# A change to a kernel

A Trainium2 kernel in raw Bass. Each change is traced through the code before it is run; then its result is given, and at the end why.

## The inputs

From the reference program:

~~~python
kernel_name = 'mk_gnn_ffn_d2_gnn_r8_3bb911'
~~~

The reference program's inputs, by name, type and shape:

~~~text
x: float32 [12500, 256]
src: int32 [212500]
dst: int32 [212500]
edge_weight: float32 [212500]
L0_gnn_W1: float32 [256, 64]
L0_gnn_b1: float32 [64]
L0_gnn_W2: float32 [64, 32]
L0_gnn_b2: float32 [32]
L0_gnn_Wd1: float32 [32, 64]
L0_gnn_bd1: float32 [64]
L0_gnn_Wd2: float32 [64, 256]
L0_gnn_bd2: float32 [256]
L0_ffn_sW1: float32 [256, 256]
L0_ffn_sb1: float32 [256]
L0_ffn_sW2: float32 [256, 128]
L0_ffn_sb2: float32 [128]
L0_ffn_sW3: float32 [128, 256]
L0_ffn_sb3: float32 [256]
L0_ffn_eW1: float32 [4, 256, 128]
L0_ffn_eb1: float32 [4, 128]
L0_ffn_eW2: float32 [4, 128, 64]
L0_ffn_eb2: float32 [4, 64]
L0_ffn_eW3: float32 [4, 64, 256]
L0_ffn_eb3: float32 [4, 256]
L0_ffn_gW: float32 [256, 4]
L0_ffn_gb: float32 [4]
L1_gnn_W: float32 [256, 256]
L1_gnn_attn_l: float32 [8, 32]
L1_gnn_attn_r: float32 [8, 32]
L1_ffn_attention_mask: float32 [8, 1, 1, 512]
L1_ffn_wr: float32 [256, 1]
L1_ffn_br: float32 [1]
L1_ffn_w1: float32 [256, 1024]
L1_ffn_b1: float32 [1024]
L1_ffn_w2: float32 [1024, 256]
L1_ffn_b2: float32 [256]
~~~

## The kernel

This version passes the check below. Parts that the changes do not touch are left out, as marked.

~~~python
import numpy as np
import concourse.bass as bass
from concourse import mybir
from contextlib import ExitStack
F32, BF16, I32 = mybir.dt.float32, mybir.dt.bfloat16, mybir.dt.int32
ALU, ACT, AX = mybir.AluOpType, mybir.ActivationFunctionType, mybir.AxisListType
P = 128
N, D = 12500, 256
E = 212500
TILES = -(-E // P)
TB = -(-TILES // P)
GW = 4
WIN = -(-N // P)
GROUPS = -(-WIN // GW)
W = GROUPS * GW
NP = W * P
SECT = 8
UNROLL = 4 * SECT
BLOCKS = -(-(TILES + WIN - 1) // UNROLL)
STEPS = BLOCKS * UNROLL
QUAD = 4
WBITS = 7
assert W <= 1 << WBITS
SLOTS = 1 << WBITS
LANES = 64
SB = -(-STEPS // P)
SP = SB * P
assert (STEPS - 1) - (TILES - 1) < W
LEAST = GW - 1
GATHERS = -(-(STEPS - LEAST * (GROUPS - 1)) // SECT) * SECT
assert (TILES - 1) + W == STEPS and SLOTS >= LEAST * GROUPS + 2 * SECT and SLOTS % LANES == 0
QUADS = STEPS // QUAD
# ... lines 33 to 38 stand in the diff
HID = 4 * D
TOP = N // 2 - 1
PICKED = -(-TOP // P)
RN = D + 1
RW = HEADS * (HD + 1) + HEADS
EPS = 1e-5
FAR = 1 << 20
NEG = -1e38
ds = bass.ds
class Own:
    def __init__(self, eng, sem):
        self.eng, self.sem, self.base, self.k = eng, sem, 0, 0
    def did(self, ins):
        ins.then_inc(self.sem, 1)
        self.k += 1
    def wait(self, back=0):
        self.eng.wait_ge(self.sem, self.base + self.k - back)
    def then(self, ins):
        self.did(ins)
        self.wait()
    def start(self):
        return self.base + self.k
    def turn(self, start, it, per):
        self.base, self.k = start + it * per, 0
# ... lines 63 to 65 left out
def over_groups(eng, body):
    with eng.Fori(0, GROUPS // 2) as gg:
        for h in range(2):
            body(gg * 2 + h, h)
    body(GROUPS - 1, 0)
# ... lines 71 to 78 left out
class Phase:
# ... lines 80 to 88 left out
    def sb(self, name, shape, dt=F32):
        return self.stack.enter_context(self.nc.sbuf_tensor(f"{self.name}_{name}", shape, dt))
    def ps(self, name, shape, dt=F32):
        return self.stack.enter_context(self.nc.psum_tensor(f"{self.name}_{name}", shape, dt))
    def sem(self, name):
        self.sems.append(self.nc.alloc_semaphore(f"{self.name}_{name}"))
        return self.sems[-1]
    def block(self):
        return self.stack.enter_context(self.nc.Block())
def bcast(ap, dims):
    return ap.to_broadcast(dims)
def constants(nc, K):
    with Phase(nc, "const") as ph:
        made, fixed = ph.sem("made"), ph.sem("fixed")
        tmp = ph.sb("tmp", [P, P])
        block = ph.block()
        @block.gpsimd
        def _(pool):
            pool.memset(K.ident[:, :], 0.0).then_inc(made, 1)
            pool.iota(K.iota[:, :], [[1, P]], base=0, channel_multiplier=0,
                      allow_small_or_imprecise_dtypes=True).then_inc(made, 1)
            pool.iota(K.real[:, :], [[P, W]], base=0, channel_multiplier=1,
                      allow_small_or_imprecise_dtypes=True).then_inc(made, 1)
            pool.iota(K.ncol[:, :], [[1, 1]], base=0, channel_multiplier=-1,
                      allow_small_or_imprecise_dtypes=True).then_inc(made, 1)
            pool.wait_ge(made, 4)
            pool.affine_select(out=K.ident[:, :], in_=K.ident[:, :], compare_op=ALU.not_equal, fill=1.0, base=0,
                               pattern=[[-1, P]], channel_multiplier=1).then_inc(made, 1)
        @block.vector
        def _(dve):
            dve.memset(K.ones[:, :], 1.0)
            dve.memset(K.onesb[:, :], 1.0)
            dve.memset(K.eps[:, :], EPS)
            dve.wait_ge(made, 5)
            dve.tensor_copy(K.iotab[:, :], K.iota[:, :])
            dve.tensor_scalar(K.real[:, :], K.real[:, :], float(N), None, ALU.is_lt)
def schedule(nc, K, src, dst, ew):
    G = GROUPS
    with Phase(nc, "sch") as ph:
# ... lines 128 to 140 left out
        first, until, jump, gat, gat_until, tile_jump, back_jump, number = (
            ph.sb(x, [G, 1]) for x in ("first", "until", "jump", "gat", "gat_until", "tile_jump", "back_jump", "number"))
# ... lines 143 to 163 left out
        padded, loaded = ph.sem("padded"), ph.sem("loaded")
        iotas, chain = ph.sem("iotas"), ph.sem("chain")
        et_ready, et_stored = ph.sem("et_ready"), ph.sem("et_stored")
        cmp_done, row_done, col_done = ph.sem("cmp_done"), ph.sem("row_done"), ph.sem("col_done")
        tile_ready, gathered = ph.sem("tile_ready"), ph.sem("gathered")
# ... lines 169 to 175 left out
        block = ph.block()
# ... lines 177 to 375 left out
        def _(act):
            for i in range(SB):
                act.wait_ge(tp_done, i + 1)
                src_t = tp[i % 3][:, :].rearrange("p (a s) -> p a s", a=3)
                act.activation(K.edges[:, :, i * P:(i + 1) * P], src_t[:, 0:2, :], ACT.Copy)
                act.activation(K.ew[:, i * P:(i + 1) * P], src_t[:, 2, :], ACT.Copy).then_inc(tp_free, 1)
            for k, bs in enumerate(thirds):
                act.wait_ge(src_turned, k + 1)
                act.activation(K.srct[:, bs[0] * P:(bs[-1] + 1) * P], tp[k % 3][:, 0:len(bs) * P], ACT.Copy
                               ).then_inc(src_kept, 1)
def gate(eng, token):
    eng.sem_inc(token, 1)
# ... lines 388 to 401 left out
def first_table(nc, K, x, w1):
    LO, HI, CHUNK, BLK = 4, 32, 64, 4
    PARTS, SLOTS_X, CHUNKS, LAG, EARLY = 3, 4, 5, 2, 3
# ... lines 405 to 411 left out
    PER = P * BLK // CHUNK
# ... lines 413 to 421 left out
    with Phase(nc, "t1") as ph:
        wt = ph.sb("wt", [P, 2, CH1])
# ... lines 424 to 443 left out
        pm = [ph.ps(f"pm{i}", [P, GW, CH1]) for i in range(2)]
# ... lines 445 to 452 left out
        block = ph.block()
        @block.sync
        def _(sp):
            def rows(g):
                slot = g % SLOTS_X
# ... lines 458 to 479 left out
            table = K.t1.rearrange("(w p) c -> p w c", p=P)
# ... lines 481 to 487 left out
        def _(pool):
            pool.memset(blank[:, :], 0.0).then_inc(blanked, 1)
            pool.wait_ge(normed, last - SLOTS_X + 1)
            pool.memset(xg[last % SLOTS_X][:, :, :], 0.0).then_inc(zeroed, 1)
        @block.vector
        def _(dve):
# ... lines 494 to 522 left out
            def stats(g):
                slot = g % SLOTS_X
# ... lines 525 to 567 left out
        def _(pe):
            def sums(u):
# ... lines 570 to 622 left out
            pe.wait_ge(evicted, GROUPS)
# ... lines 624 to 629 left out
        def _(act):
# ... lines 631 to 635 left out
            def sums_kept(u):
                n = steps_in_set(u)
                half_sets = CHUNK // n // 2
                for half in range(2):
                    use, at = use_of(u, half), first_set(u) + half * half_sets
                    act.wait_ge(pd_done, use + 1)
                    sums = pd[use % 2][:, 0:half_sets * n * PARTS * LO].rearrange("q (j k a) -> q j k a", k=n,
# ... lines 643 to 649 left out
            def turn_kept(c):
# ... lines 651 to 653 left out
                act.activation(partT[:, c, 0:n, :, :].rearrange("p k x l -> p l (k x)"), turned_part[:, :, 0:n * HI],
                               ACT.Copy).then_inc(pd_free, 1)
            def columns(g):
                act.wait_ge(turned, g + 1)
                if g >= 2:
                    act.wait_ge(mm_done, g - 1)
                act.activation(xt[g % 2][:, :, :], px[g % 2][:, :, :], ACT.Copy).then_inc(kept, 1)
            def evict(g):
                act.wait_ge(mm_done, g + 1)
                act.activation(K.acc1[:, windows(g), :], pm[g % 2][:, :, :], ACT.Copy).then_inc(evicted, 1)
            ordered_by_set(placeq, K.edges[:, 1, :]).then_inc(ordered, 1)
# ... lines 665 to 667 left out
            for g in range(GROUPS):
# ... lines 669 to 680 left out
                if g >= 2:
                    act.wait_ge(turned, g - 1)
                for i in range(GW):
                    w = g * GW + i
                    ins = act.activation(xn[g % 2][:, i, :], xg[g % SLOTS_X][:, i, :], ACT.Identity,
                                         bias=K.nmr[:, w:w + 1], scale=K.rs[:, w:w + 1])
# ... lines 687 to 696 left out
def gather_rows(pool, K, rows, table, gathered, arrived, mm_done, taken):
    counted = [arrived_by(q * QUAD + QUAD - 1) for q in range(QUADS)]
    for j in range(0, GATHERS, SECT):
        free = j + SECT - SLOTS + LEAST * GROUPS
        if free > 0:
            pool.wait_ge(mm_done, free)
        if j >= LANES:
            pool.wait_ge(arrived, 1 + next(q for q in range(QUADS) if counted[q] >= j + SECT - LANES))
        pool.sem_inc(taken, 1)
        for k in range(j, j + SECT):
            pool.indirect_dma_start(out=rows[:, k % SLOTS, :], out_offset=None, in_=table,
                                    in_offset=bass.IndirectOffsetOnAxis(ap=K.srct[:, k:k + 1], axis=0)
                                    ).then_inc(gathered[k % LANES], 16)
def rows_arrived(sp, q, gathered, arrived):
    for k in range(arrived_by(q * QUAD - 1) if q else 0, arrived_by(q * QUAD + QUAD - 1)):
        sp.wait_ge(gathered[k % LANES], 16 * (k // LANES + 1))
    sp.sem_inc(arrived, 1)
def unpack(nc, word, top):
    return [nc.s_assert_within((word >> (WBITS * i)) & ((1 << WBITS) - 1), 0, top,
                               skip_runtime_bounds_check_because="seven bits of the word")
            for i in range(QUAD)]
def quad_windows(eng, K, quad):
    return unpack(eng.bass, eng.value_load(K.wpack[0:1, ds(quad, 1)]), W - 1)
# ... lines 720 to 737 stand in the diff
            def ones_of(section, half, lap):
                act.wait_ge(stored[half], lap * 16 + 16)
                for k in range(SECT):
                    ins = act.activation(hot[:, half, k, :], K.iota[:, :], ACT.Abs,
                                         bias=K.edges[:, 1, ds(section * SECT + k, 1)], scale=-1.0)
                ins.then_inc(apart, 1)
                act.wait_ge(apart, section + 1)
                act.activation(hot[:, half, :, :], hot[:, half, :, :], ACT.Relu, bias=K.ones[:, 0:1], scale=-1.0
                               ).then_inc(made, 1)
# ... lines 747 to 764 stand in the diff
                rows_arrived(sp, q, gathered, arrived)
                sp.wait_ge(sel_ready, q + 1)
                sp.dma_start(K.selw[q], sel[:, q % RING * QUAD:(q % RING + 1) * QUAD, :].rearrange("p i n -> p (i n)")
                             ).then_inc(sel_stored[q % RING], 16)
            for q in range(RING):
# ... lines 770 to 883 stand in the diff
    R = L1 + 1 + PAIRS
    BANKS, PARTS = 3, 3
    G5 = NE + 1
    ROWS = PARTS * PARTS * G5
    WC, H1 = D + 2 * HEADS, HD + 1
    C = CH2
    with Phase(nc, "nod") as ph:
        rows = ph.sb("rows", [P, SLOTS, C])
        sel = ph.sb("sel", [P, RING * QUAD, P])
        dw1, db1 = ph.sb("dw1", [P, GW, CH1]), ph.sb("db1", [CH1, 1])
        dw2, db2 = ph.sb("dw2", [P, D]), ph.sb("db2", [P, 1])
        u = ph.sb("u", [P, GW, CH2])
# ... lines 896 to 930 left out
        at = ph.sb("at", [P, 2, D])
        pr = ph.sb("pr", [P, 2, D])
        ft = ph.sb("ft", [P, GW, RW])
        pm = [ph.ps(f"pm{i}", [P, QUAD, C]) for i in range(2)]
        px = ph.ps("px", [P, 2, GW * P])
        big = ph.ps("big", [P, GW, 512])
        po = big[:, 1:3, :].rearrange("p b (h c) -> p (b h) c", c=D)
        ring = [big[:, i, :] for i in (1, 2, 0)]
        pd = big[0:CH1, 0, :]
        pt, pg = big[:, 3, 0:P], big[:, 3, :]
        gathered = [ph.sem(f"gathered{k}") for k in range(LANES)]
        sel_loaded = [ph.sem(f"sel_loaded{q}") for q in range(RING)]
        (taken, mm_done, added, arrived, loaded, zeroed, prepared, spread_set, parted, stacked, chain, passed) = (
            ph.sem(x) for x in ("taken mm_done added arrived loaded zeroed prepared spread_set parted stacked chain "
                                "passed").split())
        (scaled, latent_turned, z_kept, d_done, d_kept, o_done, sig_done, x_loaded, x_stored, settled, rooted, ready,
         normed, turned, xt_kept) = (
            ph.sem(x) for x in ("scaled latent_turned z_kept d_done d_kept o_done sig_done x_loaded x_stored settled "
                                "rooted ready normed turned xt_kept").split())
        (ring_done, ring_kept, lg_done, shifted, exped, gated, exped2, weighed, g5_done, g5t_kept, gb_done, e2t_kept,
         out_done, f_done, f_kept, f_stored) = (
            ph.sem(x) for x in ("ring_done ring_kept lg_done shifted exped gated exped2 weighed g5_done g5t_kept "
# ... lines 953 to 968 stand in the diff
        @block.sync
        def _(sp):
            def selections(q):
                sp.dma_start(sel[:, q % RING * QUAD:(q % RING + 1) * QUAD, :].rearrange("p i n -> p (i n)"), K.selw[q]
                             ).then_inc(sel_loaded[q % RING], 16)
            def put(t, src_):
                sp.dma_start(t, src_).then_inc(loaded, 16)
            for q in range(RING - 1):
                selections(q)
            for i in range(GW):
                put(db2[i * CH2:(i + 1) * CH2, :], a["L0_gnn_b2"].unsqueeze(1))
            put(db1[:, :], a["L0_gnn_bd1"].unsqueeze(1))
            put(dw2[0:CH1, :], a["L0_gnn_Wd2"])
# ... lines 982 to 987 left out
            put(gb[:, :], a["L0_ffn_gb"].unsqueeze(0).to_broadcast([P, NE]))
# ... lines 989 to 1003 left out
            for q in range(QUADS):
                rows_arrived(sp, q, gathered, arrived)
                if q + RING - 1 < QUADS:
                    if q > 0:
                        sp.wait_ge(mm_done, q * QUAD)
                    selections(q + RING - 1)
        @block.tensor
        def _(pe):
            mm = nc.tensor.matmul
            def products(q, at_, lap, n):
                for i in range(n):
                    bank, slot = (at_ + i) % 2, (at_ + i) % RING
                    slots = quad_slots(pe, K, q + i)
                    pe.wait_ge(arrived, q + i + 1)
                    pe.wait_ge(sel_loaded[slot], lap * (16 * TURN_QUADS // RING) + 16 * ((at_ + i) // RING + 1))
                    if not isinstance(q, int) or q + i > 1:
                        pe.wait_ge(added, q * QUAD + i * QUAD)
                    for k in range(QUAD):
                        ins = mm(pm[bank][:, k, :], sel[:, slot * QUAD + k, :],
                                 rows[:, ds(slots[k], 1), :].rearrange("p a c -> p (a c)"), start=True, stop=True)
                    ins.then_inc(mm_done, QUAD)
            def latent(n):
                pe.wait_ge(f_kept, n + 1)
                pe.wait_ge(scaled, n + 1)
                nc.tensor.transpose(pt, u[:, :, :].rearrange("p w c -> p (w c)"), K.ident[:, :]).then_inc(latent_turned, 1)
# ... lines 1029 to 1048 left out
            def first(n, m):
                pe.wait_ge(ring_kept, n * R + m + 1)
                for k in range(2):
                    wt = sw1[:, k, m * P:(m + 1) * P] if m < 2 else ew1[:, m - 2, k, :]
# ... lines 1053 to 1096 left out
                ins.then_inc(f_done, 1)
            products(0, 0, 0, FIRST[0])
            pe.wait_ge(parted, 1)
            at_row = lambda j: place[:, j, :, :, :].rearrange("e j k f -> e (j k f)")
            for j in range(PARTS):
                mm(po[0:ROWS, 0, :], at_row(j), b3p[:, j, :], start=(j == 0), stop=(j == PARTS - 1))
# ... lines 1103 to 1109 stand in the diff
                    m = min(m, more - done)
                    products(q + done, at_ + done, lap, m)
                    done += m
                sums(2)
                latent(n)
                sums(1)
                widen(n)
                sums(1)
                decoded(n)
                sums(3)
                rows_turned(n, 0)
                sums(1)
                logits(n)
                for m in range(3):
                    first(n, m)
                sums(1)
                for m in range(3, L1):
                    first(n, m)
                sums(1)
# ... lines 1129 to 1142 left out
        def _(act):
            def row_block(g):
                return K.xd[rows_of_group(g), :].rearrange("(w p) c -> p w c", p=P)
            def normal_rows(n, half):
                act.wait_ge(ready, n * 2 + (half + 1))
                for i in range(GW):
                    ins = act.activation(xn[:, i, :], xg[:, i, :], ACT.Identity, bias=nm[:, i:i + 1],
                                         scale=rs[:, i:i + 1])
                ins.then_inc(normed, 1)
            def rooting(n, half):
                act.wait_ge(settled, n * 2 + (half + 1))
                act.activation(rs[:, :], st[:, :, 7], ACT.Sqrt, bias=K.eps[:, 0:1]).then_inc(rooted, 1)
            def rect(n, i, out, bias):
                act.wait_ge(ring_done, n * R + i + 1)
                act.activation(out, ring[i % BANKS], ACT.Relu, bias=bias).then_inc(ring_kept, 1)
            act.sem_inc(ring_kept, BANKS)
            act.sem_inc(f_kept, 1)
            act.sem_inc(f_stored, 16)
            act.sem_inc(x_stored, 16)
            act.wait_ge(loaded, 16 * LOADS)
            act.wait_ge(stacked, 1)
# ... lines 1164 to 1171 stand in the diff
                act.activation(zt[:, :], pt, ACT.Relu, bias=db2[:, 0:1]).then_inc(z_kept, 1)
                act.wait_ge(d_done, n + 1)
                act.activation(dt[0:CH1, :], pd, ACT.Relu, bias=db1[:, 0:1]).then_inc(d_kept, 1)
                act.wait_ge(o_done, n + 1)
                act.activation(sg[:, :, :], po, ACT.Sigmoid).then_inc(sig_done, 1)
# ... lines 1177 to 1187 left out
                act.activation(g5t[:, :], pg[0:ROWS, :], ACT.Copy).then_inc(g5t_kept, 1)
# ... lines 1189 to 1198 left out
                act.activation(ft[:, :, HEADS * H1:RW], big[:, :, D:D + HEADS], ACT.Copy).then_inc(f_kept, 1)
# ... lines 1200 to 1203 left out
            act.wait_ge(x_stored, GROUPS * 16 + 16)
            act.wait_ge(f_stored, GROUPS * 16 + 16)
        @block.vector
        def _(dve):
# ... lines 1208 to 1227 left out
            dve.wait_ge(loaded, 16 * LOADS)
# ... lines 1229 to 1233 left out
            for i in range(2):
                own.then(tt(pr[:, :, :], pw[:, :, 0:D], at[:, i, :].unsqueeze(1).to_broadcast([P, 2, D]), ALU.mult))
# ... lines 1236 to 1238 left out
            over = lambda t: t.unsqueeze(2).to_broadcast(X4)
            X5 = [P, GW, NE, NE]
            def add(q, at_, n):
                for i in range(n):
                    s = q * QUAD + i * QUAD
                    ws = quad_windows(dve, K, q + i)
                    dve.wait_ge(mm_done, s + QUAD)
                    for k in range(QUAD):
                        to = K.acc2[:, ds(ws[k], 1), :].rearrange("p a c -> p (a c)")
# ... lines 1248 to 1254 stand in the diff
            def statistics(n, half):
                for i in range(GW):
                    own.did(dve.bn_stats(st[:, i, 0:6], xg[:, i, :]))
                own.wait()
                gate(dve, passed)
# ... lines 1260 to 1268 left out
            def columns(n, half):
                dve.wait_ge(turned, n * 2 + (half + 1))
                dve.tensor_copy(xt[:, :, :], px[:, :, :]).then_inc(xt_kept, 1)
            def gates(n):
# ... lines 1273 to 1296 left out
                own.then(tt(g5[:, :, 0:NE], gt[:, :, :], over(sm[:, :]), ALU.mult))
                left = g5
                for k in range(PARTS):
                    own.then(dve.tensor_copy(gp[:, :, :, k, :],
                                             left[:, :, :].unsqueeze(2).to_broadcast([P, GW, PARTS, G5])))
# ... lines 1302 to 1307 left out
                    dve.wait_ge(gb_done, n * PAIRS + q + 1)
                    dve.wait_ge(ring_kept, n * R + BANKS + L1 + 1 + q + 1)
                    tt(e2t[:, q, :], e2[:, q, :], px[:, q, :], ALU.mult).then_inc(e2t_kept, 1)
            GATES = 17 + 5
            PER = 2 * (1 + 2 * GW + 1) + GATES
# ... lines 1313 to 1319 stand in the diff
                    nonlocal done
                    m = min(m, more - done)
                    add(q + done, at_ + done, m)
                    done += m
                scale(n, q)
                sums(4)
# ... lines 1326 to 1329 left out
                sums(1)
                inverses(n, 0)
                sums(2)
                columns(n, 0)
                sums(1)
                gates(n)
                sums(3)
                gated_experts(n)
                sums(1)
# ... lines 1339 to 1348 left out
def segment_flags(nc, K):
    with Phase(nc, "flag") as ph:
# ... lines 1351 to 1354 left out
        loaded, chain, made, stored = (ph.sem(x) for x in ("loaded", "chain", "made", "stored"))
        block = ph.block()
        segs = P // HEADS
        def backward(eng, i):
            at = K.thd[1, :].rearrange("(b g s) -> s g b", g=HEADS, s=segs)
            eng.dma_start(at[segs - 1 - i], th[i::segs, 1, :]).then_inc(stored, 16)
        @block.sync
        def _(sp):
            def keys(shift):
                return K.keyd[P + shift:P + shift + SP * P].rearrange("(b p e) -> p b e", p=P, e=P)
            sp.dma_start(ks[:, :, 1:P + 1], keys(0)).then_inc(loaded, 16)
            sp.dma_start(ks[:, :, 0:1], keys(-1)[:, :, 0:1]).then_inc(loaded, 16)
            sp.dma_start(ks[:, :, P + 1:P + 2], keys(1)[:, :, P - 1:P]).then_inc(loaded, 16)
            sp.wait_ge(made, 1)
            sp.dma_start(K.fld.rearrange("(b p) e -> p b e", p=P), flb[:, :, :]).then_inc(stored, 16)
            sp.dma_start(K.thd[0, :].rearrange("(b p) -> p b", p=P), th[:, 0, :]).then_inc(stored, 16)
            for i in range(0, segs, 2):
                backward(sp, i)
            sp.wait_ge(stored, 16 * (2 + segs))
        @block.scalar
        def _(act):
            act.wait_ge(made, 1)
            for i in range(1, segs, 2):
                backward(act, i)
        @block.vector
        def _(dve):
            own = Own(dve, chain)
            own.did(dve.memset(flb[:, :, :], 0.0))
            dve.wait_ge(loaded, 48)
            own.then(dve.tensor_tensor(fl[:, :, :], ks[:, :, 1:P + 2], ks[:, :, 0:P + 1], ALU.not_equal))
            own.then(dve.tensor_scalar(fl[:, :, :], fl[:, :, :], NEG, None, ALU.mult))
            own.did(dve.tensor_copy(flb[:, :, 0:P + 1], fl[:, :, :]))
            for i in range(2):
                own.did(dve.tensor_reduce(th[:, i, :], fl[:, :, i:i + P], AX.X, ALU.min))
            own.wait()
            dve.sem_inc(made, 1)
def attention(nc, K):
    SEGS, SECTS = P // HEADS, 6
    NB, NQ, SLOTS = STEPS // SEGS, SEGS // QUAD, SECTS * SECT
    PERIOD, PARTS, LONG = 3, 3, 9
    AHEAD = 2 * LONG
# ... lines 1396 to 1398 left out
    TURNS = (NB - 3) // LONG
    assert PERIOD * SEGS == SLOTS and SEGS == 2 * SECT and LONG % PERIOD == 0 and TURNS * LONG + 2 < NB
    with Phase(nc, "att") as ph:
        idx = ph.sb("idx", [P, AHEAD * SECT], I32)
        rows = ph.sb("rows", [P, SLOTS, RW])
        sel = ph.sb("sel", [P, SEGS, P])
# ... lines 1405 to 1419 left out
        pm = [ph.ps(f"pm{i}", [P, 512]) for i in range(QUAD)]
# ... lines 1421 to 1428 left out
        gathered = [ph.sem(f"gathered{k}") for k in range(SECTS)]
# ... lines 1430 to 1436 left out
        block = ph.block()
# ... lines 1438 to 1444 left out
        slot = lambda i, s: i % PERIOD * SEGS + s
        @block.sync
        def _(sp):
# ... lines 1448 to 1472 left out
            def body(b, more, most, further):
                if most:
                    sp.wait_ge(m_ready, b + 2)
                    flags(b + 2)
                for q in range(NQ):
                    if q == 2 and further:
                        sp.wait_ge(t_ready, b + 3)
                        places(b + 3)
                    if more:
                        sp.wait_ge(mm_done, b * SEGS + (q + 1) * QUAD)
                        selections(b + 1, q)
# ... lines 1484 to 1508 left out
        def _(act):
# ... lines 1510 to 1568 left out
            def body(turn, i, more, most):
# ... lines 1570 to 1591 left out
        def _(pe):
# ... lines 1593 to 1627 left out
            def sums(b, i, q, k0=0, k1=QUAD):
                if k0 == 0:
                    pe.wait_ge(weighed, b * NQ + q + 1)
                    pe.wait_ge(sel_loaded[q], b * 16 + 16)
                for k in range(k0, k1):
                    s = q * QUAD + k
                    pe.wait_ge(added, b * SEGS + s + 1)
                    mm(pm[k][:, 0:WIDTH], sel[:, s, :], rows[:, slot(i, s), 0:WIDTH],
                       start=True, stop=True).then_inc(mm_done, 1)
# ... lines 1637 to 1644 left out
            def body(turn, i, more, most):
# ... lines 1646 to 1673 left out
        def _(dve):
# ... lines 1675 to 1709 left out
            def exponents(n):
# ... lines 1711 to 1713 left out
                first, e = slice(0, HEADS), slice(P, P + HEADS)
# ... lines 1715 to 1731 left out
            def places(b, q):
                ws = quad_windows(dve, K, b * NQ + q)
# ... lines 1734 to 1740 left out
            def rescale(b, i, where):
                at, order = where
# ... lines 1743 to 1748 left out
            def add(b, q, where, k0=0, k1=QUAD):
                at, order = where
# ... lines 1751 to 1755 left out
            AHEAD = 1 + 1
            PER = AHEAD + 1 + 6 + 1
# ... lines 1758 to 1769 left out
            def body(turn, i, more, most):
# ... lines 1771 to 1804 left out
def attended(nc, K, wr, br, out):
    last = lambda g: isinstance(g, int) and g == GROUPS - 1
    far = lambda g: isinstance(g, int) and g >= GROUPS - 2
    with Phase(nc, "elu") as ph:
# ... lines 1809 to 1817 left out
        loaded, rows_out, base_out = ([ph.sem(f"{x}{i}") for i in range(2)] for x in ("loaded", "rows_out", "base_out"))
        chain, passed, low_ready, exped, used, settled, rooted, scaled, normed, based, weighted = (
            ph.sem(x) for x in ("chain", "passed", "low_ready", "exped", "used", "settled", "rooted", "scaled", "normed",
                                "based", "weighted"))
        block = ph.block()
        @block.sync
        def _(sp):
# ... lines 1825 to 1833 left out
            def body(g, h):
# ... lines 1835 to 1838 left out
                if last(g):
                    first = g * GW * P
# ... lines 1841 to 1857 left out
        def _(dve):
# ... lines 1859 to 1899 left out
            QUOTIENTS, ROWS, WEIGHTS, SCALES = 3, 2 + 2 * GW, GW + 2, 2
            PER = QUOTIENTS + ROWS + WEIGHTS + SCALES
            quotients(0, 0)
            dve.wait_ge(weights_in, 32)
            def body(g, h):
                own.turn(QUOTIENTS - WEIGHTS, g, PER)
                if isinstance(g, int) and g == 0:
                    own.base, own.k = QUOTIENTS, 0
                rows_of(g, h)
                if not last(g):
                    quotients(g + 1, 1 - h)
                if not (isinstance(g, int) and g == 0):
                    weights_of(g - 1, 1 - h)
                scales(g, h)
# ... lines 1914 to 1916 left out
        def _(act):
            act.wait_ge(low_ready, 1)
            act.activation(m[0][:, :, :], m[0][:, :, :], ACT.Exp).then_inc(exped, 1)
            def body(g, h):
# ... lines 1921 to 1933 left out
        def _(pool):
            pool.sem_inc(based, 2)
            def body(g, h):
                pool.wait_ge(normed, g + 1)
                pool.wait_ge(base_out[h], (g - h) * 8 + 16)
                pool.tensor_tensor(bs[h][:, :, :], xv[h][:, :, :], xr[h][:, :, 0:D], ALU.add).then_inc(based, 1)
            over_groups_after_first(pool, body)
def choose(nc, K):
    BITS, STEP = 16, 2
    TRIED = (1 << STEP) - 1
    with Phase(nc, "top") as ph:
# ... lines 1945 to 1949 left out
        cand, cnt, over = (ph.sb(x, [P, TRIED]) for x in ("cand", "cnt", "over"))
# ... lines 1951 to 1960 left out
        chain, counted, total, lower_ready, parts_ready, rows_named = (
            ph.sem(x) for x in ("chain", "counted", "total", "lower_ready", "parts_ready", "rows_named"))
        block = ph.block()
# ... lines 1964 to 1966 left out
        def _(pool):
            pool.memset(lower[:, :], 1.0).then_inc(lower_ready, 1)
            pool.wait_ge(lower_ready, 1)
            pool.affine_select(out=lower[:, :], in_=lower[:, :], compare_op=ALU.is_gt, fill=0.0, base=0,
                               pattern=[[1, P]], channel_multiplier=-1).then_inc(lower_ready, 1)
# ... lines 1972 to 2071 left out
def feed_forward(nc, K, w1, b1, w2, b2, out):
    M = HID // P
    RING = 4
# ... lines 2075 to 2077 left out
    with Phase(nc, "ffn") as ph:
# ... lines 2079 to 2087 left out
        py = ph.ps("py", [P, GW, D])
        rows_fetched = [ph.sem(f"rows_fetched{g}") for g in range(SETS)]
        base_fetched = [ph.sem(f"base_fetched{g}") for g in range(SETS)]
        loaded, turned, xt_kept, h_done, h_kept, y_done, y_used, y_ready, stored, chain = (
            ph.sem(x) for x in ("loaded", "turned", "xt_kept", "h_done", "h_kept", "y_done", "y_used", "y_ready",
                                "stored", "chain"))
        block = ph.block()
        @block.sync
        def _(sp):
            sp.dma_start(w1t[:, :, :], w1.rearrange("(k p) c -> p k c", p=P)).then_inc(loaded, 16)
            sp.dma_start(b1t[:, :], b1.rearrange("(m p) -> p m", p=P)).then_inc(loaded, 16)
            sp.dma_start(w2t[:, :, :], w2.rearrange("(k p) c -> p k c", p=P)).then_inc(loaded, 16)
            sp.dma_start(b2t[:, :], b2.unsqueeze(0).to_broadcast([P, D])).then_inc(loaded, 16)
# ... lines 2101 to 2120 left out
        def _(act):
            act.sem_inc(h_kept, RING)
            act.wait_ge(loaded, 64)
            for g in range(SETS):
                n = len(tiles(g)) * P
                for m in range(M):
                    act.wait_ge(h_done, g * M + m + 1)
                    act.activation(h1[:, m, 0:n], ring[m % RING][:, 0:n], ACT.Gelu_apprx_tanh, bias=b1t[:, m:m + 1]
                                   ).then_inc(h_kept, 1)
        @block.tensor
        def _(pe):
            def turn(g):
                pe.wait_ge(rows_fetched[g], 16 * len(tiles(g)))
                pe.wait_ge(xt_kept, g)
                for i, t in enumerate(tiles(g)):
                    for k in range(2):
                        ins = nc.tensor.transpose(px[:, k, i * P:(i + 1) * P], xr[:, t, k * P:(k + 1) * P],
                                                  K.ident[:, :])
                ins.then_inc(turned, 1)
            turn(0)
            pe.wait_ge(loaded, 64)
            for g in range(SETS):
# ... lines 2143 to 2153 left out
                pe.wait_ge(h_kept, RING + (g + 1) * M)
# ... lines 2155 to 2160 left out
        def _(dve):
            own = Own(dve, chain)
            def columns(g):
                n = len(tiles(g)) * P
                dve.wait_ge(turned, g + 1)
                dve.tensor_copy(xt[g % 2][:, :, 0:n], px[:, :, 0:n]).then_inc(xt_kept, 1)
            dve.wait_ge(loaded, 64)
# ... lines 2168 to 2184 left out
def build(nc, a, out, until=None, dump=None):
    K = Kept()
    with ExitStack() as stack:
        stack.enter_context(nc.allow_non_contiguous_dma(reason="biases over partitions, a few hundred elements"))
        def sb(name, shape, dt=F32):
            return stack.enter_context(nc.sbuf_tensor(name, shape, dt))
        def dram(name, shape, dt=F32):
            return nc.dram_tensor(name, shape, dt, kind="Internal").ap()
        K.etd = dram("edge_tiles", [TB * P, 3 * P])
        K.keyd = dram("keys", [P + SP * P + P])
        K.t1 = dram("table1", [NP, CH1])
        K.t2 = dram("table2", [NP, CH2])
        K.xd = dram("x_spilled", [NP, D])
        K.xnd = dram("x_normal", [NP, RN])
        K.ftd = dram("ft_rows", [NP, RW])
        K.fld = dram("flags", [SP, P + 2], BF16)
        K.srcd = dram("source_tiles", [TB * P, P])
        K.selw = dram("weighted_selections", [STEPS // QUAD, P, QUAD * P])
        K.thd = dram("crossings", [2, SP])
        K.seld = dram("selections", [STEPS // QUAD, P, QUAD * P])
        K.reld = dram("places", [SP * P], BF16)
        K.ident, K.ones, K.iota = sb("ident", [P, P]), sb("ones", [P, P]), sb("iota", [P, P])
        K.onesb, K.iotab = sb("onesb", [P, P], BF16), sb("iotab", [P, P], BF16)
        K.eps = sb("eps", [P, 1])
        K.real, K.ncol = sb("real", [P, W]), sb("ncol", [P, 1])
        K.iotaw = K.iota[:, 0:W]
        K.edges = sb("edges", [P, 2, SP])
        K.wpack = sb("wpack", [1, SP // QUAD], I32)
        K.wcol, K.order = sb("wcol", [P, SB]), sb("order", [1, GROUPS], I32)
        K.dis = sb("dis", [P, W])
        K.a2 = sb("a2", [P, W, HEADS])
        K.mv, K.rs, K.nmr = sb("mv", [P, W, 2]), sb("rs", [P, W]), sb("nmr", [P, W])
        constants(nc, K)
        with ExitStack() as stack2:
            K.ew = stack2.enter_context(nc.sbuf_tensor("edge_w", [P, SP], F32))
            K.spack = stack2.enter_context(nc.sbuf_tensor("slots_packed", [1, SP // QUAD], I32))
            K.srct = stack2.enter_context(nc.sbuf_tensor("sources", [P, SP], I32))
            schedule(nc, K, a["src"], a["dst"], a["edge_weight"])
            segment_flags(nc, K)
            K.acc2 = stack2.enter_context(nc.sbuf_tensor("acc2", [P, W, CH2], F32))
# ... lines 2225 to 2234 stand in the diff
        K.wv, K.picked = sb("wv", [P, W]), sb("picked", [P, PICKED], I32)
        with nc.sbuf_tensor("sums", [P, W, HEADS, HD + 1], F32) as acc:
            K.acc = acc
            attention(nc, K)
            if until == "att":
                return dump(nc, K)
# ... lines 2241 to 2243 left out
def kernel(**inputs):
# ... lines 2245 to 2248 left out
    aps = {name: nc.dram_tensor(name, v.shape, mybir.dt.from_np(v.dtype), kind="ExternalInput").ap()
# ... lines 2250 to 2253 left out
~~~

## The check

Each version is built for the chip and then run in the instruction-level simulator with its race detector on. The run must end, and the outputs must be finite and agree with the reference within bounds. A version can fail by a data race, a semaphore race, a deadlock, NaN or inf, wrong values, a read of memory that it has not written, or a refusal by the build. The simulator fills memory that was never written with NaN and refuses most reads of bytes that still belong to an earlier tile.

## Change 1, to the kernel above

~~~diff
--- before.py
+++ after.py
@@ -33,6 +33,8 @@
 PER_TURN = 5
 TURNS = GROUPS // PER_TURN
 TURN_QUADS = QUADS // TURNS
+FIRST = [-(-QUADS * (j + 1) // GROUPS) for j in range(PER_TURN + 1)]
+LENGTHS = [FIRST[j + 1] - FIRST[j] for j in range(PER_TURN)]
 assert TURNS * PER_TURN == GROUPS and TURNS * TURN_QUADS == QUADS and TURN_QUADS % QUAD == 0
 CH1, CH2 = 64, 32
 HEADS, HD = 8, 32
@@ -720,18 +722,41 @@
 def quad_slots(pe, K, quad):
     return unpack(pe.bass, pe.value_load(K.spack[0:1, ds(quad, 1)], min_val=0, max_val=(1 << WBITS * QUAD) - 1),
                   SLOTS - 1)
-def graph_sum(nc, K, name, table, acc, C):
-    RING = 4
-    with Phase(nc, name) as ph:
+def rows_of_group(g):
+    return ds(g * (GW * P), GW * P)
+def turns(eng, segment):
+    with eng.Fori(0, TURNS - 1) as t:
+        for j in range(PER_TURN):
+            segment(t * PER_TURN + j, t, j, LENGTHS[j])
+    for j in range(PER_TURN):
+        segment((TURNS - 1) * PER_TURN + j, TURNS - 1, j, LENGTHS[j] if j < PER_TURN - 1 else 0)
+def group_of(eng, K, k):
+    return eng.value_load(K.order[0:1, ds(k, 1)], min_val=0, max_val=GROUPS - 1)
+def row_bias(sp, tile, bias, sem):
+    sp.dma_start(tile, bias.unsqueeze(0).to_broadcast([P, bias.shape[0]])).then_inc(sem, 16)
+def first_sum(nc, K, b1, w2):
+    RING, C, HALF = 4, CH1, 2
+    TURN_SECTIONS = TURN_QUADS * QUAD // SECT
+    LATER = 4
+    section_at = lambda j: -(-FIRST[j] * QUAD // SECT)
+    assert TURN_SECTIONS % HALF == 0 and TURN_QUADS % RING == 0
+    with Phase(nc, "conv1") as ph:
         rows = ph.sb("rows", [P, SLOTS, C])
-        hot = ph.sb("hot", [P, 2, SECT, P])
-        stored = [ph.sem(f"stored{h}") for h in range(2)]
+        hot = ph.sb("hot", [P, HALF, SECT, P])
+        stored = [ph.sem(f"stored{h}") for h in range(HALF)]
         sel = ph.sb("sel", [P, RING * QUAD, P])
+        wt, bt = ph.sb("wt", [CH1, CH2]), ph.sb("bt", [P, CH1])
+        u, tb = ph.sb("u", [P, GW, CH1]), ph.sb("tb", [P, GW, CH2])
+        ht = ph.sb("ht", [CH1, GW * P])
         pm = [ph.ps(f"pm{i}", [P, QUAD, C]) for i in range(RING)]
+        pt, pv = ph.ps("pt", [CH1, GW * P]), ph.ps("pv", [P, GW, CH2])
         gathered = [ph.sem(f"gathered{k}") for k in range(LANES)]
         sel_stored = [ph.sem(f"sel_stored{q}") for q in range(RING)]
         taken, sel_ready, mm_done, added, arrived, apart, made = (
             ph.sem(x) for x in ("taken", "sel_ready", "mm_done", "added", "arrived", "apart", "made"))
+        loaded, biased, turned, kept, table_done, scaled, table_stored, chain, passed = (
+            ph.sem(x) for x in ("loaded", "biased", "turned", "kept", "table_done", "scaled", "table_stored", "chain",
+                                "passed"))
         block = ph.block()
         @block.scalar
         def _(act):
@@ -747,18 +772,36 @@
                 act.wait_ge(made, section + 1)
                 act.dma_start(K.seld[ds(section * 2, 2)].rearrange("q p f -> p q f"),
                               hot[:, half, :, :].rearrange("p (q i) n -> p q (i n)", i=QUAD)).then_inc(stored[half], 16)
-            for h in range(2):
+            def sections(t, at, n):
+                for i in range(at, at + n):
+                    ones_of(t * TURN_SECTIONS + i, i % HALF, t * (TURN_SECTIONS // HALF) + i // HALF)
+            for h in range(HALF):
                 act.sem_inc(stored[h], 16)
-            with act.Fori(0, STEPS // SECT // 2) as lap:
-                for h in range(2):
-                    ones_of(lap * 2 + h, h, lap)
-            for h in range(2):
-                act.wait_ge(stored[h], 16 + STEPS // SECT // 2 * 16)
+            act.sem_inc(table_done, 1)
+            act.sem_inc(table_stored, 16)
+            sections(0, 0, section_at(0))
+            def segment(n, t, j, more):
+                g = group_of(act, K, n)
+                act.wait_ge(turned, n + 2)
+                act.wait_ge(table_done, n + 1)
+                act.activation(ht[:, :], pt[:, :], ACT.Relu).then_inc(kept, 1)
+                at, count = section_at(j), section_at(j + 1) - section_at(j) if more else 0
+                sections(t, at, min(LATER, count))
+                act.wait_ge(scaled, n + 2)
+                act.dma_start(K.t2[rows_of_group(g), :].rearrange("(w p) c -> p w c", p=P), tb[:, :, :]
+                              ).then_inc(table_stored, 16)
+                sections(t, at + LATER, max(0, count - LATER))
+            turns(act, segment)
+            for h in range(HALF):
+                act.wait_ge(stored[h], 16 + STEPS // SECT // HALF * 16)
+            act.wait_ge(table_stored, 16 + GROUPS * 16)
         @block.gpsimd
         def _(pool):
-            gather_rows(pool, K, rows, table, gathered, arrived, mm_done, taken)
+            gather_rows(pool, K, rows, K.t1, gathered, arrived, mm_done, taken)
         @block.sync
         def _(sp):
+            sp.dma_start(wt[:, :], w2).then_inc(loaded, 16)
+            row_bias(sp, bt[:, :], b1, loaded)
             for q in range(RING):
                 sp.sem_inc(sel_stored[q], 16)
             for q in range(QUADS):
@@ -770,114 +813,91 @@
                 sp.wait_ge(sel_stored[q], 16 + QUADS // RING * 16)
         @block.vector
         def _(dve):
-            def select(q, lap, first):
-                dve.wait_ge(sel_stored[q], lap * 16 + 16)
+            own = Own(dve, chain)
+            tt = dve.tensor_tensor
+            def select(slot, lap, first):
+                dve.wait_ge(sel_stored[slot], lap * 16 + 16)
                 for i in range(QUAD):
                     s = first + i
-                    ins = dve.tensor_scalar(sel[:, q * QUAD + i, :], K.iota[:, :], K.edges[:, 1, ds(s, 1)],
+                    ins = dve.tensor_scalar(sel[:, slot * QUAD + i, :], K.iota[:, :], K.edges[:, 1, ds(s, 1)],
                                             K.ew[:, ds(s, 1)], ALU.is_equal, ALU.mult)
                 ins.then_inc(sel_ready, 1)
+            def sums(t, at, n):
+                for i in range(at, at + n):
+                    q, s = t * TURN_QUADS + i, t * (TURN_QUADS * QUAD) + i * QUAD
+                    ws = quad_windows(dve, K, q)
+                    select((i + 1) % RING, t * (TURN_QUADS // RING) + (i + 1) // RING, s + QUAD)
+                    dve.wait_ge(mm_done, s + QUAD)
+                    for k in range(QUAD):
+                        to = K.acc1[:, ds(ws[k], 1), :].rearrange("p a c -> p (a c)")
+                        dve.wait_ge(added, s + k + 1)
+                        tt(to, to, pm[i % RING][:, k, :], ALU.add).then_inc(added, 1)
+            def over(g, c):
+                return K.dis[:, ds(g * GW, GW)].unsqueeze(2).to_broadcast([P, GW, c])
+            def biased_sums(n, t, j):
+                g = group_of(dve, K, n)
+                dve.wait_ge(added, t * (TURN_QUADS * QUAD) + (FIRST[j] * QUAD + 1))
+                dve.wait_ge(turned, n + 1)
+                own.then(tt(u[:, :, :], K.acc1[:, ds(g * GW, GW), :], over(g, CH1), ALU.mult))
+                own.then(tt(u[:, :, :], u[:, :, :], bt[:, :].unsqueeze(1).to_broadcast([P, GW, CH1]), ALU.add))
+                dve.sem_inc(biased, 1)
+                return g
+            def table_rows(n, g):
+                dve.wait_ge(table_done, n + 2)
+                dve.wait_ge(table_stored, n * 16 + 16)
+                own.then(tt(tb[:, :, :], pv[:, :, :], over(g, CH2), ALU.mult))
+                dve.sem_inc(scaled, 1)
+                own.then(dve.tensor_copy(K.acc2[:, ds(g * GW, GW), :], tb[:, :, :]))
+            PER = 4
             dve.sem_inc(added, 1)
+            dve.sem_inc(turned, 1)
+            dve.wait_ge(loaded, 32)
             select(0, 0, 0)
-            with dve.Fori(0, QUADS // RING) as b:
-                for q in range(RING):
-                    s = b * (RING * QUAD) + q * QUAD
-                    ws = quad_windows(dve, K, b * RING + q)
-                    select((q + 1) % RING, b + (q + 1) // RING, s + QUAD)
-                    dve.wait_ge(mm_done, s + QUAD)
-                    for i in range(QUAD):
-                        a = acc[:, ds(ws[i], 1), :].rearrange("p a c -> p (a c)")
-                        dve.wait_ge(added, s + i + 1)
-                        dve.tensor_tensor(a, a, pm[q][:, i, :], ALU.add).then_inc(added, 1)
+            sums(0, 0, FIRST[0])
+            start = own.start()
+            def segment(n, t, j, more):
+                own.turn(start, n, PER)
+                g = biased_sums(n, t, j)
+                sums(t, FIRST[j], min(3, more))
+                table_rows(n, g)
+                sums(t, FIRST[j] + 3, max(0, more - 3))
+                assert own.k == PER
+            turns(dve, segment)
         @block.tensor
         def _(pe):
-            with pe.Fori(0, QUADS // RING) as b:
-                for q in range(RING):
-                    slots = quad_slots(pe, K, b * RING + q)
-                    pe.wait_ge(sel_ready, b * RING + q + 1)
-                    pe.wait_ge(arrived, b * RING + q + 1)
-                    for i in range(QUAD):
-                        ins = nc.tensor.matmul(pm[q][:, i, :], sel[:, q * QUAD + i, :],
-                                               rows[:, ds(slots[i], 1), :].rearrange("p a c -> p (a c)"),
+            def products(t, at, n):
+                for i in range(at, at + n):
+                    q = t * TURN_QUADS + i
+                    slots = quad_slots(pe, K, q)
+                    pe.wait_ge(sel_ready, q + 1)
+                    pe.wait_ge(arrived, q + 1)
+                    for k in range(QUAD):
+                        ins = nc.tensor.matmul(pm[i % RING][:, k, :], sel[:, i % RING * QUAD + k, :],
+                                               rows[:, ds(slots[k], 1), :].rearrange("p a c -> p (a c)"),
                                                start=True, stop=True)
                     ins.then_inc(mm_done, QUAD)
-def row_bias(sp, tile, bias, sem):
-    sp.dma_start(tile, bias.unsqueeze(0).to_broadcast([P, bias.shape[0]])).then_inc(sem, 16)
-def scaled_sums(dve, K, u, acc, bias, g):
-    for i in range(GW):
-        w = g * GW + i
-        ins = dve.scalar_tensor_tensor(out=u[:, i, :], in0=acc[:, ds(w, 1), :].rearrange("p a c -> p (a c)"),
-                                       scalar=K.dis[:, ds(w, 1)], in1=bias, op0=ALU.mult, op1=ALU.add)
-    return ins
-def second_table(nc, K, b1, w2):
-    with Phase(nc, "t2") as ph:
-        wt, bt = ph.sb("wt", [CH1, CH2]), ph.sb("bt", [P, CH1])
-        u = [ph.sb(f"u{i}", [P, GW, CH1]) for i in range(2)]
-        v = [ph.sb(f"v{i}", [P, GW, CH1]) for i in range(2)]
-        ht = [ph.sb(f"ht{i}", [CH1, GW * P]) for i in range(2)]
-        pt = [ph.ps(f"pt{i}", [CH1, GW * P]) for i in range(2)]
-        pm = [ph.ps(f"pm{i}", [P, GW, CH2]) for i in range(2)]
-        loaded, summed, relued, turned, kept, mm_done, scaled, stored, passed = (
-            ph.sem(x) for x in ("loaded", "summed", "relued", "turned", "kept", "mm_done", "scaled", "stored",
-                                "passed"))
-        block = ph.block()
-        @block.vector
-        def _(dve):
-            dve.wait_ge(loaded, 32)
-            dve.sem_inc(scaled, 2)
-            scaled_sums(dve, K, u[0], K.acc1, bt[:, :], 0).then_inc(summed, 1)
-            def body(g, h):
-                if not (isinstance(g, int) and g == GROUPS - 1):
-                    dve.wait_ge(relued, g + 2)
-                    scaled_sums(dve, K, u[1 - h], K.acc1, bt[:, :], g + 1).then_inc(summed, 1)
-                dve.wait_ge(mm_done, g + 3)
-                for i in range(GW):
-                    w = g * GW + i
-                    ins = dve.tensor_scalar(K.acc2[:, ds(w, 1), :].rearrange("p a c -> p (a c)"), pm[h][:, i, :],
-                                            K.dis[:, ds(w, 1)], None, ALU.mult)
-                ins.then_inc(scaled, 1)
-            over_groups(dve, body)
-        @block.scalar
-        def _(act):
-            act.sem_inc(turned, 2)
-            act.sem_inc(mm_done, 2)
-            act.sem_inc(relued, 1)
-            def body(g, h):
-                act.wait_ge(summed, g + 1)
-                act.wait_ge(turned, g + 1)
-                act.activation(v[h][:, :, :], u[h][:, :, :], ACT.Relu).then_inc(relued, 1)
-                act.wait_ge(turned, g + 3)
-                act.wait_ge(mm_done, g + 1)
-                act.activation(ht[h][:, :], pt[h][:, :], ACT.Copy).then_inc(kept, 1)
-            over_groups(act, body)
-        @block.tensor
-        def _(pe):
+            pe.sem_inc(kept, 1)
+            pe.sem_inc(scaled, 1)
             pe.wait_ge(loaded, 32)
-            def body(g, h):
-                pe.wait_ge(relued, g + 2)
+            products(0, 0, FIRST[0])
+            def segment(n, t, j, more):
+                products(t, FIRST[j], min(1, more))
+                pe.wait_ge(biased, n + 1)
+                pe.wait_ge(kept, n + 1)
                 gate(pe, passed)
                 for i in range(GW):
-                    ins = nc.tensor.transpose(pt[h][:, i * P:(i + 1) * P], v[h][:, i, :], K.ident[:, :])
+                    ins = nc.tensor.transpose(pt[:, i * P:(i + 1) * P], u[:, i, :], K.ident[:, :])
                 ins.then_inc(turned, 1)
-                pe.wait_ge(kept, g + 1)
-                pe.wait_ge(scaled, g + 1)
+                products(t, FIRST[j] + 1, min(1, more))
+                pe.wait_ge(kept, n + 2)
+                pe.wait_ge(scaled, n + 1)
                 for i in range(GW):
-                    ins = nc.tensor.matmul(pm[h][:, i, :], ht[h][:, i * P:(i + 1) * P], wt[:, :], start=True, stop=True)
-                ins.then_inc(mm_done, 1)
-            over_groups(pe, body)
-        @block.sync
-        def _(sp):
-            sp.dma_start(wt[:, :], w2).then_inc(loaded, 16)
-            row_bias(sp, bt[:, :], b1, loaded)
-            sp.wait_ge(scaled, GROUPS + 2)
-            sp.dma_start(K.t2.rearrange("(w p) c -> p w c", p=P), K.acc2[:, :, :]).then_inc(stored, 16)
-            sp.wait_ge(stored, 16)
-def rows_of_group(g):
-    return ds(g * (GW * P), GW * P)
+                    ins = nc.tensor.matmul(pv[:, i, :], ht[:, i * P:(i + 1) * P], wt[:, :], start=True, stop=True)
+                ins.then_inc(table_done, 1)
+                products(t, FIRST[j] + 2, max(0, more - 2))
+            turns(pe, segment)
 def nodes(nc, K, a):
     RING = QUAD
-    FIRST = [-(-QUADS * (j + 1) // GROUPS) for j in range(GROUPS + 1)]
-    LENGTHS = [FIRST[j + 1] - FIRST[j] for j in range(PER_TURN)]
     NE, EH1, EH2, SH1, SH2 = 4, 128, 64, 256, 128
     PAIRS = NE * EH2 // P
     L1 = 2 + NE
@@ -953,16 +973,6 @@
                                 "gb_done e2t_kept out_done f_done f_kept f_stored").split())
         block = ph.block()
         LOADS = 17 + 2 * GW + 3 + 3
-        def turns(eng, segment):
-            with eng.Fori(0, TURNS - 1) as t:
-                for j in range(PER_TURN):
-                    segment(t * PER_TURN + j, t * TURN_QUADS + FIRST[j], FIRST[j], t, LENGTHS[j])
-            t = TURNS - 1
-            for j in range(PER_TURN):
-                more = LENGTHS[j] if j < PER_TURN - 1 else 0
-                segment(t * PER_TURN + j, t * TURN_QUADS + FIRST[j], FIRST[j], t, more)
-        def group_of(eng, k):
-            return eng.value_load(K.order[0:1, ds(k, 1)], min_val=0, max_val=GROUPS - 1)
         @block.gpsimd
         def _(pool):
             gather_rows(pool, K, rows, K.t2, gathered, arrived, mm_done, taken)
@@ -1103,7 +1113,8 @@
             mm(po[0:ROWS, 2, :], at_row(0), over_pair[:, :], start=True, stop=True).then_inc(stacked, 1)
             pe.wait_ge(prepared, 1)
             pe.wait_ge(spread_set, 1)
-            def segment(n, q, at_, lap, more):
+            def segment(n, lap, j, more):
+                q, at_ = lap * TURN_QUADS + FIRST[j], FIRST[j]
                 done = 0
                 def sums(m):
                     nonlocal done
@@ -1164,8 +1175,8 @@
             act.activation(b3k[:, :], po[0:ROWS, 0, :], ACT.Copy)
             act.activation(spread[:, :, :].rearrange("k q c -> k (q c)"), po[0:ROWS, 2, :], ACT.Copy
                            ).then_inc(spread_set, 1)
-            def segment(n, q, at_, lap, more):
-                g = group_of(act, n)
+            def segment(n, lap, j, more):
+                g = group_of(act, K, n)
                 act.wait_ge(x_stored, n * 16 + 16)
                 act.dma_start(xg[:, :, :], row_block(g)).then_inc(x_loaded, 16)
                 act.wait_ge(latent_turned, n + 1)
@@ -1248,7 +1259,7 @@
                         dve.wait_ge(added, s + (k + QUAD))
                         tt(to, to, pm[(at_ + i) % 2][:, k, :], ALU.add).then_inc(added, 1)
             def scale(n, q):
-                g = group_of(dve, n)
+                g = group_of(dve, K, n)
                 dve.wait_ge(added, q * QUAD + QUAD)
                 tt(u[:, :, :], K.acc2[:, ds(g * GW, GW), :],
                    K.dis[:, ds(g * GW, GW)].unsqueeze(2).to_broadcast([P, GW, CH2]), ALU.mult).then_inc(scaled, 1)
@@ -1313,7 +1324,8 @@
             dve.sem_inc(added, QUAD)
             add(0, 0, FIRST[0])
             start = own.start()
-            def segment(n, q, at_, lap, more):
+            def segment(n, lap, j, more):
+                q, at_ = lap * TURN_QUADS + FIRST[j], FIRST[j]
                 own.turn(start, n, PER)
                 done = 0
                 def sums(m):
@@ -2225,10 +2237,7 @@
             with nc.sbuf_tensor("acc1", [P, W, CH1], F32) as acc1:
                 K.acc1 = acc1
                 first_table(nc, K, a["x"], a["L0_gnn_W1"])
-                graph_sum(nc, K, "conv1", K.t1, K.acc1, CH1)
-                if until == "conv1":
-                    return dump(nc, K)
-                second_table(nc, K, a["L0_gnn_b1"], a["L0_gnn_W2"])
+                first_sum(nc, K, a["L0_gnn_b1"], a["L0_gnn_W2"])
             nodes(nc, K, a)
             if until == "proj":
                 return dump(nc, K)
~~~

### Trace

1. The hunks, in order.
 - Module level: `FIRST` and `LENGTHS` leave `nodes`.
 - `graph_sum` becomes `first_sum`, fused with the old `second_table`. It adds wt, bt, u, tb, ht, PSUM pt and pv, and nine semaphores (loaded, biased, turned, kept, table_done, scaled, table_stored, chain, passed).
 - Scalar: selections are issued in `sections`; Relu of pt into ht; store of tb to K.t2.
 - Pool and sync: table is K.t1; two loads are added.
 - Vector: `sums`, `biased_sums`, `table_rows`. Tensor: products, transposes, pv matmuls.
 - `second_table` and `scaled_sums` go; `turns` and `group_of` become global, with new arguments for `group_of` and for the `segment` bodies; `nodes` follows.
 - `build` calls `first_sum`.

2. Constants. TILES = 1661, WIN = 98, GROUPS = 25, W = 100, STEPS = 1760, QUADS = 440, TURNS = 5, TURN_QUADS = 88. FIRST = [18, 36, 53, 71, 88, 106], LENGTHS = [18, 17, 18, 17, 18], total 88. Turn 0 with j=4 ends at 106 = 88 + 18, where turn 1 with j=0 starts. The last turn starts at 352 + 18, and j=3 ends at 352 + 88 = 440; j=4 has more = 0. Every quad is covered once.

3. Sections. `section_at` gives 9, 18, 27, 36, 44, 53; TURN_SECTIONS = 44. Counts are 9, 9, 9, 8, 9, split as 4 plus the rest. Turn 0 with j=4 runs i = 44..52: half i % 2, lap `t * 22 + i // 2`, equal to section // 2 because 44 is even. The last is 176 + 43 = 219, and the final wait is `16 + STEPS // SECT // HALF * 16` = 16 + 110*16. The count closes.

4. Selections and sums. `select((i + 1) % RING, t * 22 + (i + 1) // RING, s + QUAD)` matches the global quad since 88 % 4 = 0. At the end i = 87, t = 4: slot 0, lap 110, wait 1776, which is 16 plus 110 stores. The edge index reaches 1763, below SP = 1792.
 For pm, product q waits `sel_ready, q + 1`; that select follows the adds of q-2 in DVE order, and the adds of q-3 waited on `added` past the last add of q-4. Bank q % 4 is therefore free.
 `added` starts at 1; add k of quad q waits s + k + 1, exactly the adds before it. Closed.

5. Is the group complete when `biased_sums` reads acc1? It waits `added >= t*352 + FIRST[j]*4 + 1`; for n=0 that is 73, all 72 adds plus the seed. `nodes` waits `q * QUAD + QUAD` with a seed of QUAD, the same 72 adds over the same wpack and order. The producer of `order` is in the part left out of `schedule`, which runs before; `nodes` depends on the same property of that order.

6. u. DVE writes u after `turned >= n + 1` (one seed and n transposes), waits on chain, then `sem_inc(biased, 1)`. PE waits `biased, n + 1`. Next write, n=1, needs turned 2, so transposes of n=0 have finished reading. The first `tt` and the in-place second are separated by `own.then`, so the same-engine read-after-write the Trainium skill warns about (a DRAIN does not cover it) is guarded.

7. pt, ht, pv, tb.
 - pt: PE waits `kept, n + 1`; ACT reads after `turned, n + 2`.
 - ht: ACT waits `table_done, n + 1`, so the earlier pv matmuls have read it; PE waits `kept, n + 2`.
 - pv: PE waits `scaled, n + 1`; DVE reads after `table_done, n + 2`.
 - tb: DVE waits `table_stored, n*16 + 16`; ACT stores after `scaled, n + 2`. The copy to acc2 and the DMA both only read tb.
 For n=12 the numbers are 13 and 14, 208 and so on, all reached only by the producer named.

8. Can different increments meet a wait? `turned` is seeded by DVE, `kept` and `scaled` by PE, `table_done` and `table_stored` by ACT. At n=0 PE waits kept >= 1; ACT's increment needs turned >= 2, hence PE's transposes, which follow that wait. ACT waits table_done >= 1; PE's increment needs kept >= 2, after it. PE waits scaled >= 1; DVE's increment needs table_done >= 2. DVE waits table_stored >= 16; the first store needs scaled >= 2. Only one store is in flight, so partial DMA counts cannot mix. Closed.

9. Deadlock at n=0, quads 18 up. Select 18 was issued in `sums` of quad 17, so PE does quad 18, then needs biased 1, which needs only earlier adds. DVE goes on with quad 18 and selects 19; PE transposes, does 19, waits for kept 2. ACT finishes its nine sections, which wait only on its own activations and DMAs, and gives kept. PE runs pv, then quad 20. DVE's third sum, quad 20, needs mm_done of 20, which follows pv; then `table_done, 2` is met. SP needs sel_ready of earlier quads only, so `arrived` for 19 and 20 comes; the gather waits mm_done >= j - 45, and PE does not stop for gathers other than its own quads'. ACT's store needs scaled 2, given by DVE next. With more = 0 every products and sums call is empty and the table work still runs. No cycle.

10. Chain count: two `own.then` in `biased_sums`, two in `table_rows`; PER = 4, start 0, base 4n. The assert holds.

11. Values. Relu after a transpose equals Relu before it. The bias form dis*acc1 + b1 is kept in two operations. acc2 and t2 both get pv*dis as before. K.order is expected to name each group once, as `nodes` also needs. ACT's last wait, 16 + 400, makes t2 whole before `nodes` gathers.

12. Legality and space. pv takes ht [64,128] against wt [64,32]; pt is [64,512] fp32, exactly 2 KiB; pv 512 B. Each DVE operation has one PSUM input at most. PSUM needs six banks at one bank a tensor. SBUF growth is about 4 KiB. All SBUF pairs start at partition 0. K.acc2 is created before this phase.

13. Names. `nodes` segments on PE and DVE define q and at_ from `lap` and j; ACT's printed lines use only n and g. `row_bias`, `rows_of_group` and `group_of` are global. Some lines of these bodies are left out, as is the builder's register handling for the longer unrolled Fori bodies. The PE and DVE loops of `nodes` already unroll 88 quads.

14. Weighing. No fault stands. The riskiest new access is the read of acc1[g] in mid-sum, closed by the wait on `added` and the same order used in `nodes`; next is the PE/DVE/ACT interleave, closed in step 9. The remaining doubt is the length of the unrolled bodies. The forecast is a pass.

Verdict before the run: it passes the check (chance of passing: 85 in 100).

### Result

The version passed the check. It also gave the right result on a Trainium2 chip.

## Why change 1 passed

A near version read memory that it had not written, or went out of bounds:

~~~text
RuntimeError: Attempt to read data for psum tensor conv1_pt (id: 16) accessed memory that's potentially conflicting with
  - t1_px1 (line 94, 
~~~

From that version to this one:

~~~diff
--- before.py
+++ after.py
@@ -755,6 +755,7 @@
         taken, sel_ready, mm_done, added, arrived, apart, made = (
             ph.sem(x) for x in ("taken", "sel_ready", "mm_done", "added", "arrived", "apart", "made"))
-        loaded, biased, turned, kept, table_done, scaled, table_stored, chain = (
-            ph.sem(x) for x in ("loaded", "biased", "turned", "kept", "table_done", "scaled", "table_stored", "chain"))
+        loaded, biased, turned, kept, table_done, scaled, table_stored, chain, passed = (
+            ph.sem(x) for x in ("loaded", "biased", "turned", "kept", "table_done", "scaled", "table_stored", "chain",
+                                "passed"))
         block = ph.block()
         @block.scalar
@@ -782,10 +783,10 @@
             def segment(n, t, j, more):
                 g = group_of(act, K, n)
-                act.wait_ge(turned, n + 1)
+                act.wait_ge(turned, n + 2)
                 act.wait_ge(table_done, n + 1)
                 act.activation(ht[:, :], pt[:, :], ACT.Relu).then_inc(kept, 1)
                 at, count = section_at(j), section_at(j + 1) - section_at(j) if more else 0
                 sections(t, at, min(LATER, count))
-                act.wait_ge(scaled, n + 1)
+                act.wait_ge(scaled, n + 2)
                 act.dma_start(K.t2[rows_of_group(g), :].rearrange("(w p) c -> p w c", p=P), tb[:, :, :]
                               ).then_inc(table_stored, 16)
@@ -884,4 +885,5 @@
                 pe.wait_ge(biased, n + 1)
                 pe.wait_ge(kept, n + 1)
+                gate(pe, passed)
                 for i in range(GW):
                     ins = nc.tensor.transpose(pt[:, i * P:(i + 1) * P], u[:, i, :], K.ident[:, :])
~~~

The place that could most easily break is the new handoff of `pt` from the PE to ACT. `turned` is seeded once by `dve.sem_inc(turned, 1)`, so segment n's transposes bring it to n + 2. ACT's `act.wait_ge(turned, n + 2)` therefore holds back `act.activation(ht[:, :], pt[:, :], ACT.Relu)` until they are done.

The near version waited for `turned, n + 1`. At n = 0 the seed alone met that, and `act.sem_inc(table_done, 1)` met the other wait, so nothing held ACT for the transposes. The message names a read of `conv1_pt` over bytes that conflict with `t1_px1`, a PSUM tensor of the earlier phase: the transposes had not yet written `pt`. The rule comes from the code (a wait for the producer's data must count the seed plus the producer's own increment), and the refusal from the message.

The same hunk corrects `scaled`: with `n + 1`, the seed from `pe.sem_inc(scaled, 1)` would have let the store of `tb` start before `table_rows` wrote it (not run by itself). `gate(pe, passed)` adds no wait on ACT, so it does not explain this message; what it is for is not settled by this pair of runs.

The trace in hindsight. The forecast was right. Steps 7 and 8 decided it: `turned, n + 2` for the read of `pt`, `scaled, n + 2` for the store, and a named seeder for each semaphore. At n = 0 these need 2, one seed plus one real increment. Step 14 ranked the read of `acc1` as riskiest; the near version broke at `pt`, which step 7 had closed.

Step 5 and part of step 11 rested on the left-out making of `K.order`, and step 13 on left-out lines of `nodes` and on register handling. The pass, with the right result on the chip, settles those doubts for this input.

To carry over. When a fused pipeline seeds a semaphore so that the first reuse wait passes, recount each consumer's wait for produced data at n = 0: it must exceed the seed by the producer's own increment, while the wait for a free buffer may be met by the seed alone.
